# First full kernel: per-sample conditioning matmul, ternary FFN with exact GELU, global 4-bit quantisation and residual, on hand-placed semaphores

A Trainium2 kernel in raw Bass, reviewed for correctness before it was run.

## The reference

~~~python
import numpy as np
import jax
import jax.numpy as jnp
def _softmax(x, axis=-1):
    return jax.nn.softmax(x, axis=axis)
def _gelu(x):
    return jax.nn.gelu(x, approximate=True)
def _silu(x):
    return jax.nn.silu(x)
def _sigmoid(x):
    return jax.nn.sigmoid(x)
def _layernorm(x, axis=-1, eps=1e-05):
    m = jnp.mean(x, axis=axis, keepdims=True)
    v = jnp.var(x, axis=axis, keepdims=True)
    return (x - m) / jnp.sqrt(v + eps)
def _scatter_add(tgt, idx, src, axis=0):
    return tgt.at[idx].add(src)
def _segment_sum(src, seg, n):
    return jax.ops.segment_sum(src, seg, n)
kernel_name = 'mk_adaln_ffn_d1_seqx_r4_644fcb'
def setup_inputs(seed: int=0):
    np.random.seed(seed)
    _w = jnp.asarray
    def _rec_inputs():
        import jax
        import jax.numpy as jnp
        _rk = jax.random.key(seed)
        x = -7.109e-05 + 0.9999 * jax.random.normal(jax.random.fold_in(_rk, 1), (128, 64, 512), jnp.float32)
        _lenS = 64 - jax.random.randint(jax.random.fold_in(_rk, 7), (128,), 0, max(1, 64 // 4) + 1, jnp.int32)
        _lenS2 = 64 - jax.random.randint(jax.random.fold_in(_rk, 8), (128,), 0, max(1, 64 // 4) + 1, jnp.int32)
        itok_B_1_198 = jax.random.randint(jax.random.fold_in(_rk, 11), (128,), 1, 199, jnp.int32)
        return (x, itok_B_1_198)
    x, itok_B_1_198 = _rec_inputs()
    def _L0_cond_setup():
        import jax, jax.numpy as jnp
        import numpy as np
        B, C, T = (128, 64, 512)
        S, D = (200, 64)
        key = jax.random.key(seed)
        k1, k2, k3 = jax.random.split(key, 3)
        x = jax.random.normal(k1, (B, C, T), dtype=jnp.float32)
        conditions = jax.random.randint(k2, (B,), 0, S, dtype=jnp.int64)
        weights = jax.random.normal(k3, (S, C, D), dtype=jnp.float32) / jnp.sqrt(jnp.float32(C))
        return {'x': x, 'conditions': conditions, 'weights': weights}
    _L0_cond_all = _L0_cond_setup()
    _L0_cond_in = {k: v for k, v in _L0_cond_all.items() if k in ('weights',)}
    del _L0_cond_all
    def _L0_ffn_setup():
        import jax, jax.numpy as jnp
        import numpy as np
        THRESHOLD = 0.05
        ACT_BITS = 4
        QMAX = 2 ** (ACT_BITS - 1) - 1
        EPS = 1e-08
        def ternarize(W, threshold):
            absW = jnp.abs(W)
            delta = threshold * jnp.max(absW)
            mask = absW > delta
            n = jnp.maximum(jnp.sum(mask), 1)
            alpha = jnp.sum(jnp.where(mask, absW, 0.0)) / n
            Wt = alpha * jnp.sign(W) * mask
            return W + jax.lax.stop_gradient(Wt - W)
        def ternary_linear(x, W, b, threshold=THRESHOLD):
            Wq = ternarize(W, threshold)
            return jnp.einsum('bsd,hd->bsh', x, Wq) + b
        def fp4_activation(x):
            scale = jnp.max(jnp.abs(x)) / QMAX + EPS
            q = jnp.clip(jnp.round(x / scale), -QMAX, QMAX) * scale
            return x + jax.lax.stop_gradient(q - x)
        key = jax.random.key(seed)
        k1, k2, k3, k4, k5 = jax.random.split(key, 5)
        B, S, D, H = (2, 1024, 512, 2048)
        x = jax.random.normal(k1, (B, S, D), dtype=jnp.float32)
        W1 = jax.random.normal(k2, (H, D), dtype=jnp.float32) * (1.0 / np.sqrt(D))
        b1 = jax.random.normal(k3, (H,), dtype=jnp.float32) * 0.02
        W2 = jax.random.normal(k4, (D, H), dtype=jnp.float32) * (1.0 / np.sqrt(H))
        b2 = jax.random.normal(k5, (D,), dtype=jnp.float32) * 0.02
        return {'x': x, 'W1': W1, 'b1': b1, 'W2': W2, 'b2': b2}
    _L0_ffn_all = _L0_ffn_setup()
    _L0_ffn_in = {k: v for k, v in _L0_ffn_all.items() if k in ('W1', 'b1', 'W2', 'b2')}
    del _L0_ffn_all
    return {'x': x, 'itok_B_1_198': itok_B_1_198, 'L0_cond_weights': _L0_cond_in['weights'], 'L0_ffn_W1': _L0_ffn_in['W1'], 'L0_ffn_b1': _L0_ffn_in['b1'], 'L0_ffn_W2': _L0_ffn_in['W2'], 'L0_ffn_b2': _L0_ffn_in['b2']}
def reference(x, itok_B_1_198, L0_cond_weights, L0_ffn_W1, L0_ffn_b1, L0_ffn_W2, L0_ffn_b2):
    import jax
    import jax.numpy as jnp
    def _L0_cond_ref(x, conditions, weights):
        import jax, jax.numpy as jnp
        import numpy as np
        B, C, T = (128, 64, 512)
        S, D = (200, 64)
        w = weights[conditions]
        return jnp.einsum('bct,bcd->bdt', x, w)
    def _L0_ffn_ref(x, W1, b1, W2, b2):
        import jax, jax.numpy as jnp
        import numpy as np
        THRESHOLD = 0.05
        ACT_BITS = 4
        QMAX = 2 ** (ACT_BITS - 1) - 1
        EPS = 1e-08
        def ternarize(W, threshold):
            absW = jnp.abs(W)
            delta = threshold * jnp.max(absW)
            mask = absW > delta
            n = jnp.maximum(jnp.sum(mask), 1)
            alpha = jnp.sum(jnp.where(mask, absW, 0.0)) / n
            Wt = alpha * jnp.sign(W) * mask
            return W + jax.lax.stop_gradient(Wt - W)
        def ternary_linear(x, W, b, threshold=THRESHOLD):
            Wq = ternarize(W, threshold)
            return jnp.einsum('bsd,hd->bsh', x, Wq) + b
        def fp4_activation(x):
            scale = jnp.max(jnp.abs(x)) / QMAX + EPS
            q = jnp.clip(jnp.round(x / scale), -QMAX, QMAX) * scale
            return x + jax.lax.stop_gradient(q - x)
        h = ternary_linear(x, W1, b1)
        h = jax.nn.gelu(h, approximate=False)
        y = ternary_linear(h, W2, b2)
        return fp4_activation(y)
    x = x + _L0_ffn_ref(_L0_cond_ref(x, itok_B_1_198, L0_cond_weights), L0_ffn_W1, L0_ffn_b1, L0_ffn_W2, L0_ffn_b2)
    return x
_drawn_inputs = setup_inputs
def setup_inputs(seed=0):
    import zlib
    import numpy as np
    out = dict(_drawn_inputs(seed))
    spreads = {}
    factors = {}
    for name, (base, spread) in spreads.items():
        noise = np.random.default_rng([zlib.crc32(name.encode()), seed]).standard_normal(out[name].shape)
        drawn = base * np.exp(spread * noise) if base else spread * noise
        out[name] = jnp.asarray(drawn.astype(out[name].dtype))
    for name, factor in factors.items():
        out[name] = (out[name] * factor).astype(out[name].dtype)
    return out
~~~

## The kernel

A first version; none has passed the check yet.

The kernel runs the whole chain in one launch. It gathers each sample's 64×64 matrix by condition, multiplies it with x, ternarises W1 and W2 on chip, runs the two FFN layers with fp16 high/low splits against exact ±1 weights, then quantises with one global scale and adds x. All of y stays in SBUF, so the global maximum needs no second pass. Staging areas for weights, x and the split activations are views into y blocks not yet filled, and the weight area becomes a ring for reloading x at the end.

~~~python
import concourse.bass as bass
from concourse import mybir
from concourse.alu_op_type import AluOpType as ALU
from contextlib import ExitStack
FP32 = mybir.dt.float32
FP16 = mybir.dt.float16
I32 = mybir.dt.int32
ACT = mybir.ActivationFunctionType
AX = mybir.AxisListType
RMAX = bass.bass_isa.ReduceOp.max
RADD = bass.bass_isa.ReduceOp.add
P = 128
def build(nc, x, cond, wcond, W1, b1, W2, b2, out):
    B, C, T = x.shape
    S = wcond.shape[0]
    H = W1.shape[0]
    ROWS = B * C
    R = 512
    NB = ROWS // R
    RT = R // P
    KT = T // P
    HT = H // P
    WCH = 4
    HC = HT // WCH
    THRESHOLD, QMAX, EPS = 0.05, 7.0, 1e-8
    TOP = float(2 ** 14)
    TINY = float(2.0 ** -100)
    EXPONENT = 0x7F800000
    MAGIC = 1.5 * 2 ** 23
    HB = 4
    XS = 8
    x_v = x.rearrange("b c t -> (b c) t").rearrange("(n p) t -> p n t", p=P)
    out_v = out.rearrange("b c t -> (b c) t").rearrange("(n p) t -> p n t", p=P)
    w_rows = wcond.rearrange("s c d -> (s c) d")
    W1_v = W1.rearrange("(j p) t -> p j t", p=P)
    W2_v = W2.rearrange("(n p) h -> p n h", p=P)
    ctx = ExitStack()
    with ctx:
        def sb(name, shape, dt):
            return ctx.enter_context(nc.sbuf_tensor(name, shape, dt))
        def pb(name, shape, dt):
            return ctx.enter_context(nc.psum_tensor(name, shape, dt))
        def sem(name):
            return ctx.enter_context(nc.semaphore(name))
        y = sb("y", [P, NB, RT, T], FP32)
        wts = sb("wts", [P, 2 * KT * H + 2 * HT * R], FP16)
        T1T = wts[:, 0:KT * H].rearrange("p (k h) -> p k h", k=KT)
        T2T = wts[:, KT * H:2 * KT * H].rearrange("p (j n) -> p j n", j=HT)
        hsp = wts[:, 2 * KT * H:].rearrange("p (a j r) -> p a j r", a=2, j=HT)
        xtail = wts[:, :].bitcast(FP32).rearrange("p (s r t) -> p s r t", s=XS, r=RT)
        g = sb("g", [P, HB, R], FP32)
        b2b = sb("b2b", [P, T], FP32)
        wg = sb("wg", [P, RT, C], FP32)
        condb = sb("condb", [P, B], I32)
        idx = sb("idx", [P, B // 2], I32)
        idt = sb("idt", [P, B // 2], I32)
        ids = sb("ids", [P, RT], I32)
        ident = sb("ident", [P, P], FP16)
        idf = sb("idf", [HT, HT], FP32)
        ones = sb("ones", [P, P], FP16)
        twos = sb("twos", [P, P], FP16)
        b1r = sb("b1r", [HT, P], FP32)
        b1t = sb("b1t", [P, HT], FP32)
        st = sb("st", [P, 64], FP32)
        ymax = sb("ymax", [P, NB * RT], FP32)
        xt = y[:, NB - 2, :, :]
        csp = y[:, NB - 1, :, :].bitcast(FP16).rearrange("p r t -> p (r t)")\
            .rearrange("p (a k r) -> p a k r", a=2, k=KT)
        w1abs = y[:, 0:4, :, :].rearrange("p s r t -> p (s r) t")
        w1s = y[:, 4:8, :, :].rearrange("p s r t -> p (s r) t")
        w2s = y[:, 8:12, :, :].rearrange("p s r t -> p (s r t)").rearrange("p (n h) -> p n h", n=RT)
        t1n = y[:, 12:14, :, :].bitcast(FP16).rearrange("p s r t -> p (s r t)")\
            .rearrange("p (j t) -> p j t", j=HT)
        t2n = y[:, 12:14, :, :].bitcast(FP16).rearrange("p s r t -> p (s r t)")\
            .rearrange("p (n h) -> p n h", n=RT)
        neg1 = hsp[:, 0, :, :]
        neg2 = y[:, 2:4, :, :].bitcast(FP16).rearrange("p s r t -> p (s r t)")\
            .rearrange("p (n h) -> p n h", n=RT)
        dump = y[:, 4, :, :].rearrange("p r t -> p (r t)")
        dumpa = y[:, 5, :, :].rearrange("p r t -> p (r t)")
        cf = g[:, :, :]
        slots = iter(range(64))
        def stat(n=1):
            s = [next(slots) for _ in range(n)]
            return st[:, s[0]:s[0] + n]
        wm1, wm2 = stat(WCH), stat(WCH)
        mx1, mx1r = stat(2), stat(2)
        mx2, mx2r = stat(), stat()
        dl1, nd1, dl2, nd2 = stat(), stat(), stat(), stat()
        rs1, rs1s, rs1r = stat(WCH), stat(), stat()
        n1, n1c, sm1, alpha1, alpha1p = stat(), stat(), stat(), stat(), stat()
        ss2, ss2s, ss2r = stat(RT), stat(), stat()
        n2, alpha2 = stat(), stat()
        pm, ms, mr = stat(KT), stat(2), stat(2)
        bc, pc, rc, s_c = stat(), stat(), stat(), stat()
        bh, bh2, ph, rh, s_h = stat(), stat(), stat(), stat(), stat()
        ascale, yscale = stat(), stat()
        ym, ymr, qs, qi = stat(), stat(), stat(), stat()
        magp, magn = stat(), stat()
        psH = pb("psH", [P, HB, R], FP32)
        psC = pb("psC", [P, 2, R], FP32)
        psY = pb("psY", [P, 2, T], FP32)
        psT = [psY[:, i, :].bitcast(FP16) for i in range(2)]
        cond_loaded, b1_loaded, b2_loaded = sem("cond_loaded"), sem("b1_loaded"), sem("b2_loaded")
        w1_loaded = [sem(f"w1_loaded{c}") for c in range(WCH)]
        w2_loaded = [sem(f"w2_loaded{c}") for c in range(RT)]
        x_loaded, w_gathered = sem("x_loaded"), sem("w_gathered")
        pool_step, consts_made, ids_made = sem("pool_step"), sem("consts_made"), sem("ids_made")
        b1_turned = sem("b1_turned")
        b1_ready = sem("b1_ready")
        w1abs_made = sem("w1abs_made")
        relu_summed = sem("relu_summed")
        max1_part, max1_all = sem("max1_part"), sem("max1_all")
        max2_part, max2_all = sem("max2_part"), sem("max2_all")
        sum1_part, sum1_all = sem("sum1_part"), sem("sum1_all")
        sum2_part, sum2_all = sem("sum2_part"), sem("sum2_all")
        delta1_ready = sem("delta1_ready")
        t1_made, t2_made = sem("t1_made"), sem("t2_made")
        w_turned, w_stored = sem("w_turned"), sem("w_stored")
        n1_counted, n2_counted = sem("n1_counted"), sem("n2_counted")
        n_read = sem("n_read")
        c_made, c_copied = sem("c_made"), sem("c_copied")
        cmax_part, cmax_all = sem("cmax_part"), sem("cmax_all")
        cscale_ready, hscale_ready = sem("cscale_ready"), sem("hscale_ready")
        chi_made, c_split = sem("chi_made"), sem("c_split")
        h_summed, g_made, hhi_made, h_split = sem("h_summed"), sem("g_made"), sem("hhi_made"), sem("h_split")
        y_summed, y_stored = sem("y_summed"), sem("y_stored")
        dve_step = sem("dve_step")
        ymax_part, ymax_all, q_ready = sem("ymax_part"), sem("ymax_all"), sem("q_ready")
        xt_loaded = [sem(f"xt_loaded{s}") for s in range(XS)]
        q_rounded, q_clipped, q_whole, o_made = sem("q_rounded"), sem("q_clipped"), sem("q_whole"), sem("o_made")
        o_stored = sem("o_stored")
        block = ctx.enter_context(nc.Block())
        @block.sync
        def _(sp):
            sp.dma_start(condb[:, :], cond.rearrange("(a b) -> a b", a=1).to_broadcast([P, B])).then_inc(cond_loaded, 16)
            sp.dma_start(xt, x_v[:, 0:RT, :]).then_inc(x_loaded, 16)
            for c in range(WCH):
                sp.dma_start(w1s[:, c * HC:(c + 1) * HC, :], W1_v[:, c * HC:(c + 1) * HC, :]).then_inc(w1_loaded[c], 16)
            for n in range(RT):
                sp.dma_start(w2s[:, n, :], W2_v[:, n, :]).then_inc(w2_loaded[n], 16)
            def load_x(b, b_rows):
                sp.wait_ge(c_made, 2 * b)
                sp.dma_start(xt, b_rows).then_inc(x_loaded, 16)
            load_x(1, x_v[:, RT:2 * RT, :])
            with sp.Fori(0, NB - 2) as i:
                load_x(i + 2, x_v[:, bass.ds((i + 2) * RT, RT), :])
            def load_tail(b):
                sp.dma_start(xtail[:, b % XS, :, :], x_v[:, b * RT:(b + 1) * RT, :]).then_inc(xt_loaded[b % XS], 16)
            sp.wait_ge(h_summed, NB * HT)
            for b in range(2):
                load_tail(b)
            sp.wait_ge(y_summed, NB * RT)
            for b in range(2, XS):
                load_tail(b)
            for b in range(NB):
                sp.wait_ge(o_made, b + 1)
                sp.dma_start(out_v[:, b * RT:(b + 1) * RT, :], y[:, b, :, :]).then_inc(o_stored, 16)
                if b + XS < NB:
                    load_tail(b + XS)
            sp.wait_ge(o_stored, 16 * NB)
        @block.gpsimd
        def _(pool):
            steps = [0]
            def link(ins):
                steps[0] += 1
                ins.then_inc(pool_step, 1)
                pool.wait_ge(pool_step, steps[0])
            nc.gpsimd.iota(idx[0:C, :], [[0, B // 2]], base=0, channel_multiplier=1)
            link(nc.gpsimd.iota(idx[C:P, :], [[0, B // 2]], base=0, channel_multiplier=1))
            pool.wait_ge(cond_loaded, 16)
            cv = condb[:, :].rearrange("p (j a) -> p a j", a=2)
            for a in range(2):
                half = slice(a * C, (a + 1) * C)
                link(nc.gpsimd.tensor_scalar(idt[half, :], cv[half, a, :], 0.0, float(S), ALU.is_lt, ALU.mult))
                link(nc.gpsimd.tensor_tensor(idt[half, :], idt[half, :], cv[half, a, :], ALU.add))
            link(nc.gpsimd.tensor_scalar(idt[:, :], idt[:, :], 0.0, float(S - 1), ALU.max, ALU.min))
            link(nc.gpsimd.tensor_scalar(idt[:, :], idt[:, :], float(C), None, ALU.mult))
            link(nc.gpsimd.tensor_tensor(idx[:, :], idx[:, :], idt[:, :], ALU.add))
            def gather(b, columns):
                nc.gpsimd.tensor_copy(ids[:, :], columns).then_inc(ids_made, 1)
                pool.wait_ge(ids_made, b + 1)
                for j in range(RT):
                    nc.gpsimd.indirect_dma_start(
                        out=wg[:, j, :], out_offset=None, in_=w_rows[:, :],
                        in_offset=bass.IndirectOffsetOnAxis(ap=ids[:, j:j + 1], axis=0)).then_inc(w_gathered, 16)
            gather(0, idx[:, 0:RT])
            nc.gpsimd.memset(ident[:, :], 0.0)
            nc.gpsimd.memset(idf[:, :], 0.0)
            nc.gpsimd.memset(ones[:, :], 1.0)
            link(nc.gpsimd.memset(twos[:, :], 2.0))
            for m, n in ((ident, P), (idf, HT)):
                link(nc.gpsimd.affine_select(out=m[:, :], in_=m[:, :], compare_op=ALU.not_equal, fill=1.0,
                                             base=0, pattern=[[-1, n]], channel_multiplier=1))
            pool.sem_inc(consts_made, 1)
            def all_max_c(b):
                pool.wait_ge(cmax_part, b + 1)
                nc.gpsimd.partition_all_reduce(mr, ms, P, RMAX).then_inc(cmax_all, 1)
            all_max_c(0)
            pool.wait_ge(max1_part, 1)
            nc.gpsimd.partition_all_reduce(mx1r, mx1, P, RMAX).then_inc(max1_all, 1)
            pool.wait_ge(c_made, 2)
            gather(1, idx[:, RT:2 * RT])
            pool.wait_ge(sum1_part, 1)
            nc.gpsimd.partition_all_reduce(rs1r, rs1s, P, RADD).then_inc(sum1_all, 1)
            pool.wait_ge(max2_part, 1)
            nc.gpsimd.partition_all_reduce(mx2r, mx2, P, RMAX).then_inc(max2_all, 1)
            pool.wait_ge(sum2_part, 1)
            nc.gpsimd.partition_all_reduce(ss2r, ss2s, P, RADD).then_inc(sum2_all, 1)
            with pool.Fori(0, NB - 2) as i:
                all_max_c(i + 1)
                pool.wait_ge(c_made, 2 * i + 4)
                gather(i + 2, idx[:, bass.ds((i + 2) * RT, RT)])
            all_max_c(NB - 1)
            pool.wait_ge(ymax_part, 1)
            nc.gpsimd.partition_all_reduce(ymr, ym, P, RMAX).then_inc(ymax_all, 1)
        @block.tensor
        def _(pe):
            def condition(b, half):
                if half == 0:
                    pe.wait_ge(x_loaded, 16 * b + 16)
                    pe.wait_ge(w_gathered, 16 * RT * b + 16 * RT)
                if isinstance(b, int) and b == 0:
                    if half == 1:
                        pe.wait_ge(c_copied, 1)
                else:
                    pe.wait_ge(c_copied, 2 * b + half)
                for kk in range(KT // 2):
                    k = (KT // 2) * half + kk
                    for j in range(RT):
                        for a in range(2):
                            rows = slice(a * C, (a + 1) * C)
                            o = (kk * RT + j) * C
                            last = nc.tensor.matmul(psC[:, a, o:o + C], xt[rows, j, k * P:(k + 1) * P],
                                                    wg[rows, j, :], start=True, stop=True)
                last.then_inc(c_made, 1)
            def first(b, j, wait_bank=True):
                if wait_bank:
                    pe.wait_ge(g_made, HT * b + j - HB + 1)
                for k in range(KT):
                    for a in range(2):
                        last = nc.tensor.matmul(psH[:, j % HB, :], T1T[:, k, j * P:(j + 1) * P], csp[:, a, k, :],
                                                start=(k == 0 and a == 0), stop=(k == KT - 1 and a == 1))
                last.then_inc(h_summed, 1)
            def second(b, r, wait_bank=True):
                if wait_bank:
                    pe.wait_ge(y_stored, RT * b + r - 1)
                for j in range(HT):
                    if r == 0:
                        pe.wait_ge(h_split, HT * b + j + 1)
                    for a in range(2):
                        last = nc.tensor.matmul(psY[:, r % 2, :], hsp[:, a, j, r * P:(r + 1) * P], T2T[:, j, :],
                                                start=(j == 0 and a == 0), stop=(j == HT - 1 and a == 1))
                last.then_inc(y_summed, 1)
            def count(bank, pos, neg, ended, sem_ended, begun):
                for m in range(len(pos)):
                    nc.tensor.matmul(psC[:, bank, :], ones[:, :], pos[m], start=(begun and m == 0), stop=False)
                    last = nc.tensor.matmul(psC[:, bank, :], twos[:, :], neg[m], start=False,
                                            stop=(ended and m == len(pos) - 1))
                if ended:
                    last.then_inc(sem_ended, 1)
            pe.wait_ge(consts_made, 1)
            pe.wait_ge(b1_loaded, 16)
            nc.tensor.transpose(psH[:, 0, 0:HT], b1r[:, :], idf[:, :]).then_inc(b1_turned, 1)
            condition(0, 0)
            condition(0, 1)
            pe.wait_ge(c_copied, 2)
            pe.wait_ge(b1_ready, 1)
            for c in range(WCH):
                pe.wait_ge(t1_made, c + 1)
                for q in range(HC // 2):
                    pair = c * HC // 2 + q
                    if pair >= 2:
                        pe.wait_ge(w_stored, pair - 1)
                    for k in range(KT):
                        for u in range(2):
                            o = (2 * k + u) * P
                            last = nc.tensor.transpose(psT[pair % 2][:, o:o + P],
                                                       t1n[:, 2 * pair + u, k * P:(k + 1) * P], ident[:, :])
                    last.then_inc(w_turned, 1)
                js = range(c * HC, (c + 1) * HC)
                count(0, [t1n[:, j, :] for j in js], [neg1[:, j, :] for j in js], c == WCH - 1, n1_counted, c == 0)
                for j in {1: (0,), 2: (1,), 3: (2, 3)}.get(c, ()):
                    if j == 0:
                        pe.wait_ge(c_split, 1)
                    pe.wait_ge(w_stored, j // 2 + 1)
                    first(0, j, wait_bank=False)
            pe.wait_ge(w_stored, HT // 2)
            for j in range(HB, HT):
                first(0, j)
            for c in range(WCH):
                pe.wait_ge(t2_made, c + 1)
                for q in range(HC // 2):
                    pair = c * HC // 2 + q
                    pe.wait_ge(w_stored, HT // 2 + pair - 1)
                    for u in range(2):
                        for n in range(RT):
                            o = (RT * u + n) * P
                            h0 = (2 * pair + u) * P
                            last = nc.tensor.transpose(psT[pair % 2][:, o:o + P], t2n[:, n, h0:h0 + P], ident[:, :])
                    last.then_inc(w_turned, 1)
                hc = slice(c * HC * P, (c + 1) * HC * P)
                count(1, [t2n[:, n, hc] for n in range(RT)], [neg2[:, n, hc] for n in range(RT)],
                      c == WCH - 1, n2_counted, c == 0)
            pe.wait_ge(w_stored, HT)
            pe.wait_ge(n_read, 2)
            def block_step(i, first_block):
                condition(i + 1, 0)
                second(i, 0, wait_bank=not first_block)
                condition(i + 1, 1)
                second(i, 1, wait_bank=not first_block)
                for r in range(2, RT):
                    second(i, r)
                pe.wait_ge(c_split, i + 2)
                for j in range(HT):
                    first(i + 1, j)
            block_step(0, True)
            with pe.Fori(1, NB - 1) as i:
                block_step(i, False)
            for r in range(RT):
                second(NB - 1, r)
        @block.scalar
        def _(act):
            act.dma_start(b1r[:, :], b1.rearrange("(j p) -> j p", p=P)).then_inc(b1_loaded, 16)
            act.dma_start(b2b[:, :], b2.rearrange("(a n) -> a n", a=1).to_broadcast([P, T])).then_inc(b2_loaded, 16)
            def copy_c(b, half):
                act.wait_ge(c_made, 2 * b + half + 1)
                kk = KT // 2
                dst = cf[:, half * kk:(half + 1) * kk, :].rearrange("p k (j a d) -> p a (k j) d", a=2, d=C)
                src = psC[:, :, :].rearrange("p a (q d) -> p a q d", d=C)
                nc.scalar.activation(dst, src, ACT.Copy).then_inc(c_copied, 1)
            def high_c(b):
                act.wait_ge(cscale_ready, b + 1)
                act.wait_ge(c_copied, 2 * b + 2)
                nc.scalar.activation(csp[:, 0, :, :], cf, ACT.Copy, scale=s_c).then_inc(chi_made, 1)
            def gelu(b, j, wait_slot=True):
                act.wait_ge(h_summed, HT * b + j + 1)
                if wait_slot:
                    act.wait_ge(h_split, HT * b + j - HB + 1)
                nc.scalar.activation(g[:, j % HB, :], psH[:, j % HB, :], ACT.Gelu, bias=b1t[:, j:j + 1],
                                     scale=ascale).then_inc(g_made, 1)
            def high_h(b, j):
                act.wait_ge(g_made, HT * b + j + 1)
                nc.scalar.activation(hsp[:, 0, j, :], g[:, j % HB, :], ACT.Copy, scale=s_h).then_inc(hhi_made, 1)
            def hidden(b):
                act.wait_ge(hscale_ready, b + 1)
                act.wait_ge(c_split, b + 1)
                for j in range(HB):
                    gelu(b, j, wait_slot=False)
                    if j:
                        high_h(b, j - 1)
                for j in range(HB, HT):
                    gelu(b, j)
                    high_h(b, j - 1)
                high_h(b, HT - 1)
            copy_c(0, 0)
            copy_c(0, 1)
            for c in range(WCH):
                act.wait_ge(w1_loaded[c], 16)
                nc.scalar.activation(w1abs[:, c * HC:(c + 1) * HC, :], w1s[:, c * HC:(c + 1) * HC, :], ACT.Abs)\
                    .then_inc(w1abs_made, 1)
            high_c(0)
            act.wait_ge(delta1_ready, 1)
            act.wait_ge(w1abs_made, WCH)
            def store_t1(pair):
                act.wait_ge(w_turned, pair + 1)
                nc.scalar.activation(T1T[:, :, 2 * pair * P:2 * (pair + 1) * P],
                                     psT[pair % 2].rearrange("p (k h) -> p k h", k=KT), ACT.Copy).then_inc(w_stored, 1)
            for c in range(WCH):
                part = w1abs[:, c * HC:(c + 1) * HC, :]
                nc.scalar.activation(part, part, ACT.Relu, bias=nd1, accum_out=rs1[:, c:c + 1]).then_inc(relu_summed, 1)
                if c:
                    for q in range(HC // 2):
                        store_t1((c - 1) * HC // 2 + q)
            for q in range(HC // 2):
                store_t1((WCH - 1) * HC // 2 + q)
            hidden(0)
            for pair in range(HT // 2):
                act.wait_ge(w_turned, HT // 2 + pair + 1)
                nc.scalar.activation(T2T[:, 2 * pair:2 * pair + 2, :],
                                     psT[pair % 2].rearrange("p (j n) -> p j n", j=2), ACT.Copy).then_inc(w_stored, 1)
            with act.Fori(0, NB - 1) as i:
                act.wait_ge(h_split, HT * i + HT)
                copy_c(i + 1, 0)
                copy_c(i + 1, 1)
                high_c(i + 1)
                hidden(i + 1)
            act.wait_ge(q_ready, 1)
            def rounded(b, block_y):
                nc.scalar.activation(block_y, block_y, ACT.Identity, scale=qi, bias=magp).then_inc(q_rounded, 1)
            def whole(b, block_y):
                act.wait_ge(q_clipped, b + 1)
                nc.scalar.activation(block_y, block_y, ACT.Identity, bias=magn).then_inc(q_whole, 1)
            rounded(0, y[:, 0, :, :])
            with act.Fori(1, NB) as b:
                rounded(b, y[:, bass.ds(b, 1), :, :])
                whole(b - 1, y[:, bass.ds(b - 1, 1), :, :])
            whole(NB - 1, y[:, NB - 1, :, :])
        @block.vector
        def _(dve):
            steps = [0]
            def link(ins):
                steps[0] += 1
                ins.then_inc(dve_step, 1)
                dve.wait_ge(dve_step, steps[0])
            def bits(ap):
                return ap.bitcast(I32)
            def max_c(b, lk):
                dve.wait_ge(c_copied, 2 * b + 2)
                lk(nc.vector.tensor_reduce(pm, cf, AX.X, ALU.max, apply_absolute_value=True))
                nc.vector.tensor_reduce(ms[:, 0:1], pm, AX.X, ALU.max)
                nc.vector.tensor_reduce(ms[:, 1:2], pm, AX.X, ALU.add).then_inc(cmax_part, 1)
            def scale_c(b, lk):
                dve.wait_ge(cmax_all, b + 1)
                lk(nc.vector.tensor_scalar(bc, mr[:, 0:1], TINY, None, ALU.max))
                lk(nc.vector.tensor_scalar(bits(pc), bits(bc), EXPONENT, None, ALU.bitwise_and))
                lk(nc.vector.reciprocal(rc, pc))
                nc.vector.tensor_scalar(s_c, rc, TOP, None, ALU.mult).then_inc(cscale_ready, 1)
            def scale_h(b, lk):
                lk(nc.vector.tensor_scalar(bh, mr[:, 1:2], alpha1p, mx1r[:, 1:2], ALU.mult, ALU.add))
                lk(nc.vector.tensor_scalar(bh2, bh, TINY, None, ALU.max))
                lk(nc.vector.tensor_scalar(bits(ph), bits(bh2), EXPONENT, None, ALU.bitwise_and))
                lk(nc.vector.reciprocal(rh, ph))
                nc.vector.tensor_scalar(s_h, rh, TOP, None, ALU.mult)
                nc.vector.tensor_scalar(ascale, pc, 1.0 / TOP, alpha1, ALU.mult, ALU.mult).then_inc(hscale_ready, 1)
            def low_c(b):
                dve.wait_ge(chi_made, b + 1)
                dve.wait_ge(cscale_ready, b + 1)
                nc.vector.scalar_tensor_tensor(out=csp[:, 1, :, :].rearrange("p k r -> p (k r)"),
                                               in0=cf.rearrange("p k r -> p (k r)"), scalar=s_c,
                                               in1=csp[:, 0, :, :].rearrange("p k r -> p (k r)"),
                                               op0=ALU.mult, op1=ALU.subtract).then_inc(c_split, 1)
            def low_h(b, j):
                dve.wait_ge(hhi_made, HT * b + j + 1)
                nc.vector.scalar_tensor_tensor(out=hsp[:, 1, j, :], in0=g[:, j % HB, :], scalar=s_h,
                                               in1=hsp[:, 0, j, :], op0=ALU.mult, op1=ALU.subtract).then_inc(h_split, 1)
            def store_y(b, r, tile_y):
                dve.wait_ge(y_summed, RT * b + r + 1)
                nc.vector.scalar_tensor_tensor(out=tile_y, in0=psY[:, r % 2, :], scalar=yscale, in1=b2b[:, :],
                                               op0=ALU.mult, op1=ALU.add).then_inc(y_stored, 1)
            def max_y(b, r, tile_y, slot):
                dve.wait_ge(y_stored, RT * b + r + 1)
                nc.vector.tensor_reduce(slot, tile_y, AX.X, ALU.max, apply_absolute_value=True)
            def ternary(t, neg, w, nd, dl):
                link(nc.vector.tensor_scalar(neg, w, nd, None, ALU.is_lt))
                return nc.vector.scalar_tensor_tensor(out=t, in0=w, scalar=dl, in1=neg, op0=ALU.is_gt,
                                                      op1=ALU.subtract)
            nc.vector.memset(magp, MAGIC)
            nc.vector.memset(magn, -MAGIC)
            dve.wait_ge(b1_turned, 1)
            nc.vector.tensor_copy(b1t[:, :], psH[:, 0, 0:HT]).then_inc(b1_ready, 1)
            dve.wait_ge(b1_ready, 1)
            nc.vector.tensor_reduce(mx1[:, 1:2], b1t[:, :], AX.X, ALU.max, apply_absolute_value=True)
            for c in range(WCH):
                if c == 2:
                    max_c(0, link)
                dve.wait_ge(w1_loaded[c], 16)
                last = nc.vector.tensor_reduce(wm1[:, c:c + 1], w1s[:, c * HC:(c + 1) * HC, :], AX.XY, ALU.max,
                                               apply_absolute_value=True)
            link(last)
            nc.vector.tensor_reduce(mx1[:, 0:1], wm1, AX.X, ALU.max).then_inc(max1_part, 1)
            scale_c(0, link)
            low_c(0)
            dve.wait_ge(max1_all, 1)
            nc.vector.tensor_scalar(dl1, mx1r[:, 0:1], THRESHOLD, None, ALU.mult)
            link(nc.vector.tensor_scalar(nd1, mx1r[:, 0:1], -THRESHOLD, None, ALU.mult))
            dve.sem_inc(delta1_ready, 1)
            for c in range(WCH):
                j = slice(c * HC, (c + 1) * HC)
                flat = "p j t -> p (j t)"
                ternary(t1n[:, j, :].rearrange(flat), neg1[:, j, :].rearrange(flat), w1s[:, j, :].rearrange(flat),
                        nd1, dl1).then_inc(t1_made, 1)
            dve.wait_ge(relu_summed, WCH)
            nc.vector.tensor_reduce(rs1s, rs1, AX.X, ALU.add).then_inc(sum1_part, 1)
            dve.wait_ge(n1_counted, 1)
            nc.vector.tensor_reduce(n1, psC[:, 0, :], AX.X, ALU.add).then_inc(n_read, 1)
            dve.wait_ge(n_read, 1)
            link(nc.vector.tensor_scalar(n1c, n1, 1.0, None, ALU.max))
            dve.wait_ge(sum1_all, 1)
            link(nc.vector.scalar_tensor_tensor(out=sm1, in0=n1, scalar=dl1, in1=rs1r, op0=ALU.mult, op1=ALU.add))
            link(nc.vector.reciprocal(n1c, n1c))
            link(nc.vector.tensor_scalar(alpha1, sm1, n1c, None, ALU.mult))
            link(nc.vector.tensor_scalar(alpha1p, alpha1, float(P), None, ALU.mult))
            scale_h(0, link)
            for j in range(HT):
                low_h(0, j)
                if j % 4 == 3:
                    n = j // 4
                    dve.wait_ge(w2_loaded[n], 16)
                    last = nc.vector.tensor_reduce(wm2[:, n:n + 1], w2s[:, n, :], AX.X, ALU.max,
                                                   apply_absolute_value=True)
            link(last)
            nc.vector.tensor_reduce(mx2, wm2, AX.X, ALU.max).then_inc(max2_part, 1)
            dve.wait_ge(max2_all, 1)
            nc.vector.tensor_scalar(dl2, mx2r, THRESHOLD, None, ALU.mult)
            link(nc.vector.tensor_scalar(nd2, mx2r, -THRESHOLD, None, ALU.mult))
            dve.wait_ge(w_turned, HT // 2)
            dve.wait_ge(n1_counted, 1)
            for c in range(WCH):
                hc = slice(c * HC * P, (c + 1) * HC * P)
                ternary(t2n[:, :, hc], neg2[:, :, hc], w2s[:, :, hc], nd2, dl2).then_inc(t2_made, 1)
            dve.wait_ge(t2_made, WCH)
            for n in range(RT):
                last = nc.vector.tensor_tensor_reduce(out=dump, in0=w2s[:, n, :], in1=t2n[:, n, :], scale=1.0,
                                                      scalar=0.0, op0=ALU.mult, op1=ALU.add,
                                                      accum_out=ss2[:, n:n + 1])
            link(last)
            nc.vector.tensor_reduce(ss2s, ss2, AX.X, ALU.add).then_inc(sum2_part, 1)
            dve.wait_ge(n2_counted, 1)
            nc.vector.tensor_reduce(n2, psC[:, 1, :], AX.X, ALU.add).then_inc(n_read, 1)
            dve.wait_ge(n_read, 2)
            link(nc.vector.tensor_scalar(n2, n2, 1.0, None, ALU.max))
            link(nc.vector.reciprocal(n2, n2))
            dve.wait_ge(sum2_all, 1)
            link(nc.vector.tensor_scalar(alpha2, ss2r, n2, None, ALU.mult))
            link(nc.vector.tensor_scalar(yscale, ph, 1.0 / TOP, alpha2, ALU.mult, ALU.mult))
            dve.wait_ge(b2_loaded, 16)
            STEPS = 9
            start = steps[0]
            with dve.Fori(0, NB - 1) as i:
                done = [0]
                def lk(ins):
                    done[0] += 1
                    ins.then_inc(dve_step, 1)
                    dve.wait_ge(dve_step, STEPS * i + (start + done[0]))
                def tile_y(r):
                    return y[:, bass.ds(i, 1), r, :].rearrange("p s t -> p (s t)")
                def slot(r):
                    return ymax[:, bass.ds(RT * i + r, 1)]
                store_y(i, 0, tile_y(0))
                max_c(i + 1, lk)
                max_y(i, 0, tile_y(0), slot(0))
                store_y(i, 1, tile_y(1))
                scale_c(i + 1, lk)
                scale_h(i + 1, lk)
                low_c(i + 1)
                max_y(i, 1, tile_y(1), slot(1))
                store_y(i, 2, tile_y(2))
                max_y(i, 2, tile_y(2), slot(2))
                store_y(i, 3, tile_y(3))
                max_y(i, 3, tile_y(3), slot(3))
                lk(nc.vector.tensor_scalar(yscale, ph, 1.0 / TOP, alpha2, ALU.mult, ALU.mult))
                for j in range(HT):
                    low_h(i + 1, j)
                assert done[0] == STEPS, done
            steps[0] += STEPS * (NB - 1)
            b = NB - 1
            for r in range(RT):
                store_y(b, r, y[:, b, r, :])
                if r:
                    max_y(b, r - 1, y[:, b, r - 1, :], ymax[:, RT * b + r - 1:RT * b + r])
            dve.wait_ge(y_stored, RT * NB)
            link(nc.vector.tensor_reduce(ymax[:, RT * NB - 1:RT * NB], y[:, b, RT - 1, :], AX.X, ALU.max,
                                         apply_absolute_value=True))
            nc.vector.tensor_reduce(ym, ymax[:, :], AX.X, ALU.max).then_inc(ymax_part, 1)
            dve.wait_ge(ymax_all, 1)
            link(nc.vector.tensor_scalar(qs, ymr, 1.0 / QMAX, EPS, ALU.mult, ALU.add))
            nc.vector.reciprocal(qi, qs).then_inc(q_ready, 1)
            def clipped(b, block_y):
                dve.wait_ge(q_rounded, b + 1)
                nc.vector.tensor_scalar(block_y, block_y, MAGIC + QMAX, MAGIC - QMAX, ALU.min, ALU.max)\
                    .then_inc(q_clipped, 1)
            def added(b, block_y):
                dve.wait_ge(q_whole, b + 1)
                dve.wait_ge(xt_loaded[b % XS], 16 * (b // XS + 1))
                nc.vector.scalar_tensor_tensor(out=block_y.rearrange("p r t -> p (r t)"),
                                               in0=block_y.rearrange("p r t -> p (r t)"), scalar=qs,
                                               in1=xtail[:, b % XS, :, :].rearrange("p r t -> p (r t)"),
                                               op0=ALU.mult, op1=ALU.add).then_inc(o_made, 1)
            for b in range(NB + 1):
                if b < NB:
                    clipped(b, y[:, b, :, :])
                if b:
                    added(b - 1, y[:, b - 1, :, :])
_INS = ['x', 'itok_B_1_198', 'L0_cond_weights', 'L0_ffn_W1', 'L0_ffn_b1', 'L0_ffn_W2', 'L0_ffn_b2']
def kernel(**inputs):
    import numpy as _np
    import concourse.bacc as _bacc
    from concourse import mybir as _mybir
    from concourse.bass_utils import run_bass_kernel_spmd as _run
    nc = _bacc.Bacc("TRN2", target_bir_lowering=False, num_devices=1)
    arrays, args = {}, []
    for name in _INS:
        a = _np.ascontiguousarray(inputs[name])
        arrays[f"in_{name}"] = a
        args.append(nc.dram_tensor(f"in_{name}", a.shape, _mybir.dt.from_np(a.dtype), kind="ExternalInput").ap())
    out = nc.dram_tensor("out_0", arrays["in_x"].shape, FP32, kind="ExternalOutput").ap()
    build(nc, *args, out)
    r = _run(nc, [arrays], core_ids=[0])
    return r.results[0]["out_0"]
~~~

## The check

The check is the build for the chip, then a run in the instruction-level simulator with its race detector on. The run must end, and the outputs must be finite and agree with the reference within bounds. The ways it can end:

A. it passes
B. a data race: two accesses to the same memory (SBUF, PSUM or DRAM) that nothing orders, a PSUM bank conflict among them
C. a semaphore race: a wait that different increments can meet, or an increment or clear that is not ordered with a wait and can change what the wait sees
D. deadlock or hang: instructions wait on each other for ever, whether the build finds the cycle, the simulator stops, or the run times out
E. NaN or inf turns up in an output or on the way
F. wrong values: finite, but they differ from the reference by more than the check allows
G. a read of memory that was never written or still holds another tile's data, or an access out of bounds
H. the build refuses the kernel: no space, an operand or instruction that the hardware rules do not allow, or a check of the builder such as low-precision accumulation
I. the chip stops the program with an error

## The review, before the run

**Space.** The large SBUF tensors are y at 128 KiB, wts at 64 KiB, g at 8 KiB, b2b at 2 KiB and wg at 1 KiB. With the small ones the total is about 206 KiB per partition, and the Trainium skill's SBUF page gives about 208 KiB usable. PSUM is 4+2+2 banks, exactly 8. `st` uses 62 of 64 columns.

**Aliases inside y, in order of risk.** Blocks 0–13 hold weight staging, block 14 is `xt`, and block 15 is `csp`.
- Blocks 0–13: DVE has passed `relu_summed`, `n1_counted` and `n2_counted` before the first `store_y`, so every ACT and PE reader is finished. Safe.
- Block 15: `store_y(15, 0)` needs `y_summed` 61. PE reaches that only after every `first(15, j)`, the last readers of `csp`. Safe.
- Block 14: `xt = y[:, NB - 2, :, :]` is last read by `condition(15, 0)` and `condition(15, 1)`. PE's last trip, i = 14, runs `condition(i + 1, 0)`, `second(i, 0)`, `condition(i + 1, 1)`, `second(i, 1)`.
  - `second(14, 0)` raises `y_summed` to 57. DVE's `store_y(i, 0, tile_y(0))` waits for exactly RT*14+0+1 = 57, then writes y[:, 14, 0, 0:512].
  - `condition(15, 1)` comes after that increment. It reads `xt[rows, j, k * P:(k + 1) * P]` for k = 2, 3 and j = 0..3, so it reads y[:, 14, 0, 256:512].
  - DVE waits on `c_copied` only in `max_c(i + 1, lk)`, which follows the store. Nothing earlier on DVE depends on `c_made` 32.
  - The DVE write and the PE reads are therefore unordered, and they overlap in time. Blocks 0–13 have no such overlap. `store_y(14, 1)` waits for 58, after the condition, and is safe.

**Other buffers.**
- `g`/`cf`: `copy_c` waits `h_split` 16i+16, and `hidden` waits `c_split`. Safe.
- `hsp`: `high_h(i+1, ·)` follows `first(i+1, ·)`, which follows all `second(i, ·)`. `neg1` is released through `n1_counted` and `hscale_ready`. Safe.
- `csp` rewrite: `c_copied` 2i+4 follows `first(i, ·)` in PE order. Safe.
- `xtail`: slots 0–1 cover T1T and wait `h_summed` 256; slots 2–7 wait `y_summed` 64; reuse waits `o_made`. Safe.
- `wg`, `ids` and the reload of `xt` wait `c_made` for the preceding block. Safe.

**PSUM.** `psH` is released by `g_made`, `psY` by `y_stored` or `w_stored`, and `psC` by `c_copied` and `n_read`. The two row halves of `condition` write different banks, as the Trainium skill's PSUM page requires for different row tiles. Counting accumulates in one bank with a single start.

**Semaphores.**
- The DVE loop makes 1+3+4+1 = 9 linked steps, matching `STEPS`.
- `cmax_part` and `cmax_all` both reach 16.
- Four gathers add 64 per block, and the wait asks for the full 64(b+1).
- x loads are one in flight, and tail loads have one semaphore per slot. No wait is met by a partial mix.

**Deadlock.** `second(i, 2)` needs `store_y(i, 0)`, the first DVE step. `second(i, 3)` needs `store_y(i, 1)`, which needs `copy_c(i+1, 1)`, whose matmuls are already issued. `c_split` follows through Pool and ACT without needing later PE work. No cycle.

**Indices and numerics.** Gather rows are cond*64+c, and the layout of `cf` matches (j a d). Scaled values stay below 2^15, inside fp16. High plus low parts against ±1 keep nearly fp32 accuracy. The magic-number rounding is to nearest even, and the clip comes before the subtraction. Every operand is written before it is read. Isolated rounding ties remain a small risk.

**Build.** The remaining doubt is builder details: the int32 mask immediate, dynamic slices followed by rearrange, and iota on the upper half.

**Least trusted place:** the `store_y(i, 0, ...)` of trip 14 against `condition(15, 1)` on block 14.

A 0.05, B 0.77, C 0.02, D 0.02, E 0.01, F 0.05, G 0.01, H 0.06, I 0.01

Forecast: B.

## The result

The version failed with a data race.

~~~text
RaceCondition: Single-core race (core 0)
WRITE(y) without proper synchronization with prior op WRITE(y) which is DVE instruction #72, but this WRITE is only synchronized with DVE instructions through #71.
Prior Instruction I-1994 : DVE TENSOR_TENSOR_REDUCE wait:S[t2_made]>=4 out=[dt.float32@y_set+8192:[[32768, 128], [1, 2048]], dt.float32@st_set+29:[[64, 128], [1, 1]]] in=[dt.float32@y_set+16384:[[32768, 128], [1, 2048]], dt.float16@y_set+49152:[[65536, 128], [1, 2048]], 0, 1] isa_opcode=174 verify=True op_name=TENSOR_TENSOR_REDUCE rd1_en=True subdim=0 shape=CustomDveShape.TTSS imm2=0.0 row=1 perf_max=0 stateful=False 
Current Instruction I-1995 : DVE TENSOR_TENSOR_REDUCE out=[dt.float32@y_set+8192:[[32768, 128], [1, 2048]], dt.float32@st_set+30:[[64, 128], [1, 1]]] in=[dt.float32@y_set+18432:[[32768, 128], [1, 2048]], dt.float16@y_set+51200:[[65536, 128], [1, 2048]], 0, 1] isa_opcode=174 verify=True op_name=TENSOR_TENSOR_REDUCE rd1_en=True subdim=0 shape=CustomDveShape.TTSS imm2=0.0 row=1 perf_max=0 stateful=False 
~~~

## The repair

A later version passed the same check. Against the failing version:

~~~diff
--- before.py
+++ after.py
@@ -42,7 +42,10 @@
             return ctx.enter_context(nc.psum_tensor(name, shape, dt))
         def sem(name):
             return ctx.enter_context(nc.semaphore(name))
-        y = sb("y", [P, NB, RT, T], FP32)
+        NY = NB - 2
+        y = sb("y", [P, NY, RT, T], FP32)
+        yx = sb("yx", [P, RT, T], FP32)
+        yc = sb("yc", [P, RT, T], FP32)
         wts = sb("wts", [P, 2 * KT * H + 2 * HT * R], FP16)
         T1T = wts[:, 0:KT * H].rearrange("p (k h) -> p k h", k=KT)
         T2T = wts[:, KT * H:2 * KT * H].rearrange("p (j n) -> p j n", j=HT)
@@ -63,8 +66,10 @@
         b1t = sb("b1t", [P, HT], FP32)
         st = sb("st", [P, 64], FP32)
         ymax = sb("ymax", [P, NB * RT], FP32)
-        xt = y[:, NB - 2, :, :]
-        csp = y[:, NB - 1, :, :].bitcast(FP16).rearrange("p r t -> p (r t)")\
+        def y_of(b):
+            return y[:, b, :, :] if b < NY else (yx, yc)[b - NY][:, :, :]
+        xt = yx[:, :, :]
+        csp = yc[:, :, :].bitcast(FP16).rearrange("p r t -> p (r t)")\
             .rearrange("p (a k r) -> p a k r", a=2, k=KT)
         w1abs = y[:, 0:4, :, :].rearrange("p s r t -> p (s r) t")
         w1s = y[:, 4:8, :, :].rearrange("p s r t -> p (s r) t")
@@ -105,6 +110,7 @@
         w1_loaded = [sem(f"w1_loaded{c}") for c in range(WCH)]
         w2_loaded = [sem(f"w2_loaded{c}") for c in range(RT)]
         x_loaded, w_gathered = sem("x_loaded"), sem("w_gathered")
+        pool_waited = sem("pool_waited")
         pool_step, consts_made, ids_made = sem("pool_step"), sem("consts_made"), sem("ids_made")
         b1_turned = sem("b1_turned")
         b1_ready = sem("b1_ready")
@@ -124,7 +130,7 @@
         cscale_ready, hscale_ready = sem("cscale_ready"), sem("hscale_ready")
         chi_made, c_split = sem("chi_made"), sem("c_split")
         h_summed, g_made, hhi_made, h_split = sem("h_summed"), sem("g_made"), sem("hhi_made"), sem("h_split")
-        y_summed, y_stored = sem("y_summed"), sem("y_stored")
+        y_summed, y_stored, y_maxed = sem("y_summed"), sem("y_stored"), sem("y_maxed")
         dve_step = sem("dve_step")
         ymax_part, ymax_all, q_ready = sem("ymax_part"), sem("ymax_all"), sem("q_ready")
         xt_loaded = [sem(f"xt_loaded{s}") for s in range(XS)]
@@ -155,7 +161,7 @@
                 load_tail(b)
             for b in range(NB):
                 sp.wait_ge(o_made, b + 1)
-                sp.dma_start(out_v[:, b * RT:(b + 1) * RT, :], y[:, b, :, :]).then_inc(o_stored, 16)
+                sp.dma_start(out_v[:, b * RT:(b + 1) * RT, :], y_of(b)).then_inc(o_stored, 16)
                 if b + XS < NB:
                     load_tail(b + XS)
             sp.wait_ge(o_stored, 16 * NB)
@@ -180,6 +186,7 @@
             def gather(b, columns):
                 nc.gpsimd.tensor_copy(ids[:, :], columns).then_inc(ids_made, 1)
                 pool.wait_ge(ids_made, b + 1)
+                pool.sem_inc(pool_waited, 1)
                 for j in range(RT):
                     nc.gpsimd.indirect_dma_start(
                         out=wg[:, j, :], out_offset=None, in_=w_rows[:, :],
@@ -195,6 +202,7 @@
             pool.sem_inc(consts_made, 1)
             def all_max_c(b):
                 pool.wait_ge(cmax_part, b + 1)
+                pool.sem_inc(pool_waited, 1)
                 nc.gpsimd.partition_all_reduce(mr, ms, P, RMAX).then_inc(cmax_all, 1)
             all_max_c(0)
             pool.wait_ge(max1_part, 1)
@@ -391,11 +399,11 @@
             def whole(b, block_y):
                 act.wait_ge(q_clipped, b + 1)
                 nc.scalar.activation(block_y, block_y, ACT.Identity, bias=magn).then_inc(q_whole, 1)
-            rounded(0, y[:, 0, :, :])
-            with act.Fori(1, NB) as b:
-                rounded(b, y[:, bass.ds(b, 1), :, :])
-                whole(b - 1, y[:, bass.ds(b - 1, 1), :, :])
-            whole(NB - 1, y[:, NB - 1, :, :])
+            rounded(0, y_of(0))
+            for b in range(1, NB):
+                rounded(b, y_of(b))
+                whole(b - 1, y_of(b - 1))
+            whole(NB - 1, y_of(NB - 1))
         @block.vector
         def _(dve):
             steps = [0]
@@ -438,9 +446,11 @@
                 dve.wait_ge(y_summed, RT * b + r + 1)
                 nc.vector.scalar_tensor_tensor(out=tile_y, in0=psY[:, r % 2, :], scalar=yscale, in1=b2b[:, :],
                                                op0=ALU.mult, op1=ALU.add).then_inc(y_stored, 1)
-            def max_y(b, r, tile_y, slot):
+            def max_y(b, r, tile_y, slot, wait_last=True):
                 dve.wait_ge(y_stored, RT * b + r + 1)
-                nc.vector.tensor_reduce(slot, tile_y, AX.X, ALU.max, apply_absolute_value=True)
+                if wait_last:
+                    dve.wait_ge(y_maxed, RT * b + r)
+                nc.vector.tensor_reduce(slot, tile_y, AX.X, ALU.max, apply_absolute_value=True).then_inc(y_maxed, 1)
             def ternary(t, neg, w, nd, dl):
                 link(nc.vector.tensor_scalar(neg, w, nd, None, ALU.is_lt))
                 return nc.vector.scalar_tensor_tensor(out=t, in0=w, scalar=dl, in1=neg, op0=ALU.is_gt,
@@ -501,10 +511,9 @@
                 ternary(t2n[:, :, hc], neg2[:, :, hc], w2s[:, :, hc], nd2, dl2).then_inc(t2_made, 1)
             dve.wait_ge(t2_made, WCH)
             for n in range(RT):
-                last = nc.vector.tensor_tensor_reduce(out=dump, in0=w2s[:, n, :], in1=t2n[:, n, :], scale=1.0,
-                                                      scalar=0.0, op0=ALU.mult, op1=ALU.add,
-                                                      accum_out=ss2[:, n:n + 1])
-            link(last)
+                link(nc.vector.tensor_tensor_reduce(out=dump, in0=w2s[:, n, :], in1=t2n[:, n, :], scale=1.0,
+                                                    scalar=0.0, op0=ALU.mult, op1=ALU.add,
+                                                    accum_out=ss2[:, n:n + 1]))
             nc.vector.tensor_reduce(ss2s, ss2, AX.X, ALU.add).then_inc(sum2_part, 1)
             dve.wait_ge(n2_counted, 1)
             nc.vector.tensor_reduce(n2, psC[:, 1, :], AX.X, ALU.add).then_inc(n_read, 1)
@@ -515,43 +524,42 @@
             link(nc.vector.tensor_scalar(alpha2, ss2r, n2, None, ALU.mult))
             link(nc.vector.tensor_scalar(yscale, ph, 1.0 / TOP, alpha2, ALU.mult, ALU.mult))
             dve.wait_ge(b2_loaded, 16)
+            def block_step(i, tile_y, slot, lk, first_block):
+                max_c(i + 1, lk)
+                store_y(i, 0, tile_y(0))
+                max_y(i, 0, tile_y(0), slot(0), wait_last=not first_block)
+                store_y(i, 1, tile_y(1))
+                scale_c(i + 1, lk)
+                scale_h(i + 1, lk)
+                low_c(i + 1)
+                max_y(i, 1, tile_y(1), slot(1))
+                for r in range(2, RT):
+                    store_y(i, r, tile_y(r))
+                    max_y(i, r, tile_y(r), slot(r))
+                lk(nc.vector.tensor_scalar(yscale, ph, 1.0 / TOP, alpha2, ALU.mult, ALU.mult))
+                for j in range(HT):
+                    low_h(i + 1, j)
+            def tiles_of(b):
+                return lambda r: y_of(b)[:, r, :], lambda r: ymax[:, RT * b + r:RT * b + r + 1]
+            block_step(0, *tiles_of(0), link, True)
             STEPS = 9
-            start = steps[0]
-            with dve.Fori(0, NB - 1) as i:
+            start = steps[0] - STEPS
+            with dve.Fori(1, NY) as i:
                 done = [0]
                 def lk(ins):
                     done[0] += 1
                     ins.then_inc(dve_step, 1)
                     dve.wait_ge(dve_step, STEPS * i + (start + done[0]))
-                def tile_y(r):
-                    return y[:, bass.ds(i, 1), r, :].rearrange("p s t -> p (s t)")
-                def slot(r):
-                    return ymax[:, bass.ds(RT * i + r, 1)]
-                store_y(i, 0, tile_y(0))
-                max_c(i + 1, lk)
-                max_y(i, 0, tile_y(0), slot(0))
-                store_y(i, 1, tile_y(1))
-                scale_c(i + 1, lk)
-                scale_h(i + 1, lk)
-                low_c(i + 1)
-                max_y(i, 1, tile_y(1), slot(1))
-                store_y(i, 2, tile_y(2))
-                max_y(i, 2, tile_y(2), slot(2))
-                store_y(i, 3, tile_y(3))
-                max_y(i, 3, tile_y(3), slot(3))
-                lk(nc.vector.tensor_scalar(yscale, ph, 1.0 / TOP, alpha2, ALU.mult, ALU.mult))
-                for j in range(HT):
-                    low_h(i + 1, j)
+                block_step(i, lambda r: y[:, bass.ds(i, 1), r, :].rearrange("p s t -> p (s t)"),
+                           lambda r: ymax[:, bass.ds(RT * i + r, 1)], lk, False)
                 assert done[0] == STEPS, done
-            steps[0] += STEPS * (NB - 1)
-            b = NB - 1
+            steps[0] += STEPS * (NY - 1)
+            block_step(NB - 2, *tiles_of(NB - 2), link, False)
+            tile_y, slot = tiles_of(NB - 1)
             for r in range(RT):
-                store_y(b, r, y[:, b, r, :])
-                if r:
-                    max_y(b, r - 1, y[:, b, r - 1, :], ymax[:, RT * b + r - 1:RT * b + r])
-            dve.wait_ge(y_stored, RT * NB)
-            link(nc.vector.tensor_reduce(ymax[:, RT * NB - 1:RT * NB], y[:, b, RT - 1, :], AX.X, ALU.max,
-                                         apply_absolute_value=True))
+                store_y(NB - 1, r, tile_y(r))
+                max_y(NB - 1, r, tile_y(r), slot(r))
+            dve.wait_ge(y_maxed, RT * NB)
             nc.vector.tensor_reduce(ym, ymax[:, :], AX.X, ALU.max).then_inc(ymax_part, 1)
             dve.wait_ge(ymax_all, 1)
             link(nc.vector.tensor_scalar(qs, ymr, 1.0 / QMAX, EPS, ALU.mult, ALU.add))
@@ -569,9 +577,9 @@
                                                op0=ALU.mult, op1=ALU.add).then_inc(o_made, 1)
             for b in range(NB + 1):
                 if b < NB:
-                    clipped(b, y[:, b, :, :])
+                    clipped(b, y_of(b))
                 if b:
-                    added(b - 1, y[:, b - 1, :, :])
+                    added(b - 1, y_of(b - 1))
 _INS = ['x', 'itok_B_1_198', 'L0_cond_weights', 'L0_ffn_W1', 'L0_ffn_b1', 'L0_ffn_W2', 'L0_ffn_b2']
 def kernel(**inputs):
     import numpy as _np
~~~

## Which parts matter

Each of these was run through the same check:

- only the part of the repair at lines 45 to 67 (from `y = sb("y", [P, NB, RT, T], FP32)`) of the failing version: was refused by the build ("IndexError: index 14 for dimension 1 is out of range [0, 14) for [128, 14, 4, 512]. Note bass does not support negative indexing. /   line 593, in kernel: build(nc, *args, out) /   line 139, in build: @block.sync")
- only the part of the repair at lines 108 to 127 (from `pool_step, consts_made, ids_made = sem("pool_step"), sem("consts_made"`) of the failing version: failed with a data race, as before
- the repair without its part at lines 158 to 183 (from `sp.dma_start(out_v[:, b * RT:(b + 1) * RT, :], y[:, b, :, :]).then_inc`) of the failing version: was refused by the build ("IndexError: index 14 for dimension 1 is out of range [0, 14) for [128, 14, 4, 512]. Note bass does not support negative indexing. /   line 595, in kernel: build(nc, *args, out) /   line 140, in build: @block.sync")
- the repair without its part at lines 198 to 398 (from `nc.gpsimd.partition_all_reduce(mr, ms, P, RMAX).then_inc(cmax_all, 1)`) of the failing version: was refused by the build ("IndexError: For AP AP { tensor: Py(0x7f4796c14ae0), offset: Int(0), ap: BoxedI64Pairs([[28672, 128], [2048, 14], [512, 4], [1, 512]]), const_val: None, runtime_checks: RuntimeChecks(None), dep_tracking_offset: None }, index DynSlice(start=RuntimeValue(val=RegisterHandles(handles=(RegisterHandle(name="Activation_Activation___fori_1833_i_snap_1836", engine=Activation),)), min_val=1, max_val=15, guaranteed_mod_val=0, out_of_modulus=1), size=1, step=1), with start_max=15, for dimension 1 is out of range [0, 14). This range may be overly conservative - you ca")
- the repair without its part at lines 518 to 574 (from `STEPS = 9`) of the failing version: was refused by the build ("IndexError: For AP AP { tensor: Py(0x7fc3d2120c20), offset: Int(0), ap: BoxedI64Pairs([[28672, 128], [2048, 14], [512, 4], [1, 512]]), const_val: None, runtime_checks: RuntimeChecks(None), dep_tracking_offset: None }, index DynSlice(start=RuntimeValue(val=RegisterHandles(handles=(RegisterHandle(name="DVE_DVE___fori_2043_i_snap_2046", engine=DVE),)), min_val=0, max_val=14, guaranteed_mod_val=0, out_of_modulus=1), size=1, step=1), with start_max=14, for dimension 1 is out of range [0, 14). This range may be overly conservative - you can refine it with nc.s")

## Why

The fault is in the second weight's sum on the Vector engine. The loop `for n in range(RT):` issues four `tensor_tensor_reduce` instructions, all with `out=dump`. Only after the loop does `link(last)` attach an increment and a wait, so nothing stands between the four.

The message fits these lines exactly.
- `dump` is `y[:, 4, :, :]`. A block is 4*512 = 2048 fp32 elements, so it starts at 8192. Both printed instructions write `y_set+8192`.
- Allotting the `stat` slots in order puts `ss2` at columns 29 to 32. The prior instruction writes `st_set+29`, which is n = 0. The current one writes `st_set+30`, which is n = 1.
- The inputs agree. `y_set+16384` is block 8, the start of `w2s`, and fp16 `y_set+49152` is block 12, the start of `t2n`. The second instruction is one row of 2048 further in each.

The number 72 can be counted too. The Vector instructions from the first `memset` to the end of the fourth `ternary` of W2 come to 71. `dve.wait_ge(t2_made, WCH)` therefore covers through #71. The reduce for n = 0 is #72 and carries that wait. The reduce for n = 1 has no wait, so it is known to follow #71 but not #72. Both write the same 2048 elements in each of 128 partitions, which the checker reports as an unordered write after write.

In the repair, the change that answers the message is `link(nc.vector.tensor_tensor_reduce(out=dump, ...))` inside the loop. Each reduce now raises `dve_step`, and DVE waits for it before the next one. The order is real and not hidden from the checker. By the code the results did not depend on it, because no instruction reads what the reduces leave in `dump`. The three extra steps do not upset the loop's count, because `start` is taken from `steps[0]`.

The other parts do not touch this pair of writes:
- splitting `y` into `y`, `yx` and `yc`, with `y_of`;
- unrolling the ScalarE tail and peeling the Vector loop;
- `y_maxed` and `pool_waited`.

`pool_waited` is only incremented; no line shown waits for it.

Moving `max_c(i + 1, lk)` ahead of `store_y(i, 0, tile_y(0))` is a separate matter. It makes DVE wait for `c_copied` 2i+4, hence for `condition(i + 1, 1)`, before the first store of a trip. This closes the block 14 conflict described in the review. By the code, that conflict stood in the failing version, later than the reported race.

The partial runs settle little. Declaring the new semaphores alone failed with a data race as before, which is expected, since declarations order nothing. The other four were refused with `IndexError`, because `y` with 14 blocks was still indexed with 14, or up to 14 or 15. They show only that the split and its users must change together. No run has the `link` change alone, or the repair without it. Whether it alone would pass is not run. Whether the checker would have reported block 14, and what `y_maxed`, `pool_waited` and the split were needed for, is not settled.

## On a chip

Probably only the checker objects: by the code no instruction reads `dump`, the four sums go to separate columns of `ss2`, and `link(last)` stands before block 4 is written again. No chip run is shown; the block 14 overlap is a different matter and by the code could spoil `x` for the last block, also not run.

## The review in hindsight

The letter was right, but the place named was not the one that failed. The step that went wrong is "DVE has passed `relu_summed`, `n1_counted` and `n2_counted` before the first `store_y`, so every ACT and PE reader is finished. Safe." What it says of ACT and PE readers holds by the code, but the verdict of safety reached further: it did not ask about the Vector engine's own writes into blocks 0–13 before the first `store_y`, and the review never listed `dump` as a buffer.

The code shows the gap without a run. `out=dump` does not depend on n, the loop runs four times, and `link(last)` lies outside it. Nearby, `ternary` does put `link` between two dependent Vector instructions, so the file does place waits between Vector instructions elsewhere.

The semaphore section counted the nine linked steps of the runtime loop, but did not ask which Vector instructions in the setup have no link and share an output.

The block 14 finding holds up by reading. `store_y(14, 0)` needs `y_summed` 57, `condition(15, 1)` comes after that increment on PE, and DVE waits for `c_copied` only afterwards. The repair reorders exactly these two steps. The checker stopped earlier, at setup, so no run above confirms the finding by itself.

## What to carry to other kernels

In hand-synchronised code, list scratch outputs as buffers too, even those nobody reads. Where Vector instructions write one fixed output on each trip of an unrolled loop, check for a wait between trips or an area for each trip; here a wait after the last trip was not enough for this race detector. Check same-engine pairs as well as cross-engine ones: the Trainium skill's VectorE page says that the drain between Vector instructions does not make a same-engine read after write safe.
